# A change to a kernel

A Trainium2 kernel in raw Bass. Each change is traced through the code before it is run; then its result is given, and at the end why.

## The inputs

The reference program's inputs, by name, type and shape:

~~~text
x: float32 [32, 256, 2048]
ctx_4096: float32 [32, 256, 2048]
mask_Bx1x4096_ff1: float32 [32, 1, 2048]
L0_xattn_W_in: float32 [768, 256]
L0_xattn_b_in: float32 [768]
L0_xattn_W_out: float32 [256, 256]
L0_xattn_b_out: float32 [256]
~~~

## The kernel

This version passes the check below. Lines that stand in the diff are not repeated here, as marked.

~~~python
from contextlib import ExitStack
import concourse.bass as bass
from concourse import mybir
F32 = mybir.dt.float32
F32R = mybir.dt.float32r
BF16 = mybir.dt.bfloat16
ALU = mybir.AluOpType
ACT = mybir.ActivationFunctionType
AX_X = mybir.AxisListType.X
P = 128
BATCHES, C, T = 32, 256, 2048
HEADS, DH, CHUNK = 8, 32, 64
HALVES = C // P
ROWS = P // DH
BLOCK = 512
BLOCKS = T // BLOCK
TPB = BLOCK // P
UNIT = 256
# ... lines 19 to 27 stand in the diff
BIG = 2.0 ** 80
def attention_kernel(nc, x, ctx_in, mask, w_in_t, b_in, w_out_t, b_out, out):
    stack = ExitStack()
    with stack:
        def sb(name, shape, dt):
            return stack.enter_context(nc.sbuf_tensor(name, shape, dt))
        def banks(name, n):
            return stack.enter_context(nc.psum_tensor(name, [P, n, 512], F32))
        def sem(name):
            return stack.enter_context(nc.semaphore(name))
        ctx_raw = sb("ctx_raw", [P, BLOCKS, HALVES, BLOCK], F32)
        x_raw = sb("x_raw", [P, 2, HALVES, BLOCK], F32)
        mask_all = sb("mask_all", [P, BLOCKS, BLOCK], F32)
        y = sb("y", [P, HALVES, BLOCKS, BLOCK], F32)
        z = sb("z", [P, 2, HALVES, BLOCK], F32)
        w_hi = sb("w_hi", [P, HALVES, 3 * C], F32R)
        w_lo = sb("w_lo", [P, HALVES, 3 * C], F32R)
        wo_hi = sb("wo_hi", [P, HALVES, C], F32R)
        wo_lo = sb("wo_lo", [P, HALVES, C], F32R)
        b_cols = sb("b_cols", [P, 6], F32)
# ... lines 48 to 71 stand in the diff
        mean_var = sb("mean_var", [P, HALVES, 2], F32)
        var_eps = sb("var_eps", [P, HALVES], F32)
        rstd = sb("rstd", [P, HALVES], F32)
        shift = sb("shift", [P, HALVES], F32)
        w_raw = y[:, 0, :, :].rearrange("p a b -> p (a b)")[:, 0:HALVES * 3 * C].rearrange(
# ... lines 77 to 97 stand in the diff
        q_proj = sem("q_proj")
        k_proj = sem("k_proj")
        v_proj = sem("v_proj")
        out_proj = sem("out_proj")
        q_f_done = sem("q_f_done")
        k_f_done = sem("k_f_done")
        v_done = [sem("v_done0"), sem("v_done1")]
# ... lines 105 to 118 stand in the diff
        added = sem("added")
        stats_done = sem("stats_done")
        mean_done = sem("mean_done")
        rstd_done = sem("rstd_done")
        shift_done = sem("shift_done")
        z_done = sem("z_done")
        block = stack.enter_context(nc.Block())
        def count(B, per, n):
            return B * per + n
        def there(B, n, per):
            return not isinstance(B, int) or 0 <= per * B + n < per * BATCHES
        def unit_there(B, u):
            return there(B, u, UNITS)
        def block_there(B, n):
            return there(B, n, BLOCKS)
        def batch_there(B, n=0):
            return there(B, n, 1)
        def wait(eng, semaphore, value):
            if not (isinstance(value, int) and value <= 0):
                eng.wait_ge(semaphore, value)
        def stays(B):
            return isinstance(B, int) and B == BATCHES
        def normalised(B, j, f):
            return y[:, f, j, :] if stays(B) else z[:, j % 2, f, :]
        def batches(eng, steps):
            steps(-1)
# ... lines 145 to 151 stand in the diff
            steps(BATCHES)
        @block.sync
        def _(sp):
            sp.dma_start(w_raw, w_in_t.rearrange("(h p) n -> p h n", p=P)).then_inc(w_loaded, 16)
# ... lines 156 to 163 stand in the diff
                wait(sp, ctx_lo_done, count(B, 2 * BLOCKS, 2 * (j + 1)))
                sp.dma_start(ctx_raw[:, j, :, :],
                             ctx_in[bass.ds(B + 1, 1), :, j * BLOCK:(j + 1) * BLOCK].rearrange(
                                 "b (f p) t -> p (b f) t", p=P)).then_inc(ctx_loaded[j], 16)
            def load_mask(B, j, ahead):
                if not batch_there(B, ahead):
                    return
                wait(sp, y_done, count(B, 2 * BLOCKS, 2 * (j + 1) + 2 * BLOCKS * (ahead - 1)))
                sp.dma_start(mask_all[:, j, :],
                             mask[bass.ds(B + ahead, 1), :, j * BLOCK:(j + 1) * BLOCK].rearrange(
                                 "b a t -> (b a) t").broadcast_to([P, BLOCK])).then_inc(mask_loaded[j], 16)
            def load_x(B, j):
                if not block_there(B, j):
                    return
                wait(sp, added, count(B, 2 * BLOCKS, 2 * (j - 1)))
                sp.dma_start(x_raw[:, j % 2, :, :],
                             x[bass.ds(B, 1), :, j * BLOCK:(j + 1) * BLOCK].rearrange(
                                 "b (f p) t -> p (b f) t", p=P)).then_inc(x_loaded[j % 2], 16)
            def store(B, j, f):
                if not batch_there(B, -1):
                    return
                sp.wait_ge(z_done, count(B, 2 * BLOCKS, 2 * j + f + 1 - 2 * BLOCKS))
                sp.dma_start(out[bass.ds(B - 1, 1), f * P:(f + 1) * P, j * BLOCK:(j + 1) * BLOCK].rearrange(
                    "b p t -> (b p) t"), normalised(B, j, f)).then_inc(out_stored[j % 2][f], 16)
            def steps(B):
                load_ctx(B, 0)
                load_ctx(B, 1)
                load_mask(B, 2, 0)
                load_x(B, 0)
                load_ctx(B, 2)
                load_mask(B, 3, 0)
                load_x(B, 1)
                for f in range(HALVES):
                    store(B, 0, f)
                load_ctx(B, 3)
                load_x(B, 2)
                load_mask(B, 0, 1)
                for j in (1, 2):
                    for f in range(HALVES):
                        store(B, j, f)
                load_x(B, 3)
                load_mask(B, 1, 1)
                for f in range(HALVES):
                    store(B, 3, f)
            batches(sp, steps)
            for j in range(2):
                for f in range(HALVES):
# ... lines 211 to 224 stand in the diff
                    last = pe.matmul(o_bank[:, 1, f:f + 1], wo_raw[:, h, f * P:(f + 1) * P],
                                     b_cols[:, 4 + h:5 + h], start=(h == 0), stop=(h == 1))
            last.then_inc(pe_const, 1)
            def project_qk(B, n, f, proj, col):
                terms = [(w_hi, ctx_hi), (w_lo, ctx_hi), (w_hi, ctx_lo)]
                for a, (w, c) in enumerate(terms):
                    for h in range(HALVES):
                        last = pe.matmul(proj_bank[:, f, :], w[:, h, col + f * P:col + (f + 1) * P],
                                         c[:, n % 2, h, :], start=(a == 0 and h == 0), stop=(a == 2 and h == 1))
                last.then_inc(proj, 1)
            def project_q(B, n, f):
                if not block_there(B, n):
                    return
                if f == 0:
                    pe.wait_ge(ctx_hi_done, count(B, 2 * BLOCKS, 2 * (n + 1)))
                    pe.wait_ge(ctx_lo_done, count(B, 2 * BLOCKS, 2 * (n + 1)))
                if not isinstance(B, int) or BLOCKS * B + n >= 3:
                    pe.wait_ge(y_done, count(B, 2 * BLOCKS, 2 * (n - 3) + f + 1))
                elif BLOCKS * B + n >= 1:
                    pe.wait_ge(v_done[f], count(B, BLOCKS, n))
                project_qk(B, n, f, q_proj, 0)
            def project_k(B, n, f):
                if not block_there(B, n):
                    return
                pe.wait_ge(q_f_done, count(B, 2 * BLOCKS, 2 * n + f + 1))
                project_qk(B, n, f, k_proj, C)
            def project_v(B, n, f):
                if not block_there(B, n):
                    return
                pe.wait_ge(k_f_done, count(B, 2 * BLOCKS, 2 * n + f + 1))
                for t in range(2):
                    terms = [(ctx_hi, w_hi), (ctx_hi, w_lo), (ctx_lo, w_hi)]
                    for a, (c, w) in enumerate(terms):
                        for h in range(HALVES):
                            tok = (2 * f + t) * P
                            last = pe.matmul(proj_bank[:, f, t * C:(t + 1) * C], c[:, n % 2, h, tok:tok + P],
                                             w[:, h, 2 * C:3 * C], start=(a == 0 and h == 0),
                                             stop=(a == 2 and h == 1))
                last.then_inc(v_proj, 1)
            def project_out(B, m, f):
                if not block_there(B, m):
                    return
                if f == 0:
                    pe.wait_ge(o_lo_done, count(B, UNITS, UPB * (m + 1)))
                if block_there(B, m + 2):
                    pe.wait_ge(v_done[f], count(B, BLOCKS, m + 3))
                else:
                    pe.wait_ge(y_done, count(B, 2 * BLOCKS, 2 * (m - 1) + f + 1))
                terms = [(wo_hi, o_hi), (wo_lo, o_hi), (wo_hi, o_lo)]
                for a, (w, o) in enumerate(terms):
                    for h in range(HALVES):
# ... lines 276 to 306 stand in the diff
                if h == 0:
# ... lines 308 to 314 stand in the diff
                        "p (c k) -> p c k", k=CHUNK).unsqueeze(2)
                    pe.matmul(row_bank[half, r // 2, :], ones_row[r * DH:r * DH + 1, :],
                              masked.broadcast_to([1, CPU, HALVES, CHUNK]), start=True, stop=False,
                              skip_group_check=True)
                for c in range(CPU):
                    tokens = slice(h * UNIT + c * CHUNK, h * UNIT + (c + 1) * CHUNK)
                    for f in range(HALVES):
                        at = (c * HALVES + f) * CHUNK
                        for r in range(ROWS):
                            head = slice(r * DH, (r + 1) * DH)
                            half = slice((r % 2) * CHUNK, (r % 2 + 1) * CHUNK)
                            last = pe.matmul(row_bank[half, r // 2, at:at + CHUNK], q_f[head, j % 2, f, tokens],
# ... lines 327 to 390 stand in the diff
                if part == 0:
                    act.wait_ge(ctx_loaded[n % BLOCKS], count(B, 16, 16 * (n // BLOCKS + 1)))
                    wait(act, v_proj, count(B, 2 * BLOCKS, 2 * (n - 1)))
# ... lines 394 to 432 stand in the diff
                if not block_there(B, n):
                    return
                act.wait_ge(k_proj, count(B, 2 * BLOCKS, 2 * n + f + 1))
                act.activation(k_f[:, n % 2, f, :], proj_bank[:, f, :], ACT.Identity,
                               bias=b_cols[:, 2 + f:3 + f]).then_inc(k_f_done, 1)
            def values(B, n):
                if not block_there(B, n):
                    return
# ... lines 441 to 450 stand in the diff
                if not batch_there(B, -1):
                    return
                if j == 0 and f == 0:
                    act.wait_ge(rstd_done, B)
                    act.wait_ge(shift_done, count(B, 2, 0))
                if not stays(B):
                    wait(act, out_stored[j % 2][f], count(B, 32, 16 * (j // 2) - 32))
                act.activation(normalised(B, j, f), y[:, f, j, :], ACT.Identity, bias=shift[:, f:f + 1],
                               scale=rstd[:, f:f + 1]).then_inc(z_done, 1)
            def steps(B):
# ... lines 461 to 483 stand in the diff
        def _(pool):
            pool.memset(ident[:, :], 0.0).then_inc(pool_const, 1)
            pool.wait_ge(pool_const, 1)
            pool.affine_select(out=ident[:, :], in_=ident[:, :], compare_op=ALU.not_equal, fill=1.0, base=0,
# ... lines 488 to 505 stand in the diff
                pool.wait_ge(ctx_hi_done, count(B, 2 * BLOCKS, 2 * n + part + 1))
                tokens = slice(part * UNIT, (part + 1) * UNIT)
                pool.tensor_tensor(ctx_lo[:, n % 2, :, tokens], ctx_raw[:, n % BLOCKS, :, tokens],
                                   ctx_hi[:, n % 2, :, tokens].bitcast(F32), ALU.subtract).then_inc(ctx_lo_done, 1)
            def add_residual(B, m, f):
                if not block_there(B, m):
                    return
                pool.wait_ge(y_done, count(B, 2 * BLOCKS, 2 * m + f + 1))
                if f == 0:
                    pool.wait_ge(x_loaded[m % 2], count(B, 16 * BLOCKS // 2, 16 * (m // 2 + 1)))
                part = y[:, f, m % BLOCKS, :]
                pool.tensor_tensor(part, part, x_raw[:, m % 2, f, :], ALU.add).then_inc(added, 1)
            def reciprocal_std(B):
                if not batch_there(B, -1):
                    return
                pool.wait_ge(mean_done, count(B, 2, 0))
                pool.tensor_tensor(rstd[:, :], var_eps[:, :], minus_half[:, :], ALU.pow).then_inc(rstd_done, 1)
            def steps(B):
                for u in range(UNITS):
                    j, h = u // UPB, u % UPB
                    if u == 3:
                        reciprocal_std(B)
# ... lines 528 to 564 stand in the diff
                dve.wait_ge(mask_loaded[n % BLOCKS], count(B, 16, 16 * (n // BLOCKS + 1)))
# ... lines 566 to 600 stand in the diff
                    return
# ... lines 602 to 611 stand in the diff
                    return
                dve.wait_ge(out_proj, count(B, 2 * BLOCKS, 2 * m + f + 1))
                if f == 0:
                    dve.wait_ge(mask_loaded[m % BLOCKS], count(B, 16, 16 * (m // BLOCKS + 1)))
                wait(dve, z_done, count(B, 2 * BLOCKS, 2 * (m + 1 - BLOCKS) - 1 + f))
                dve.scalar_tensor_tensor(out=y[:, f, m % BLOCKS, :], in0=proj_bank[:, f, :],
                                         scalar=b_final[:, f:f + 1], in1=mask_all[:, m % BLOCKS, :],
                                         op0=ALU.add, op1=ALU.mult).then_inc(y_done, 1)
            def statistics(B, m):
                if not block_there(B, m):
                    return
                for f in range(HALVES):
                    dve.wait_ge(added, count(B, 2 * BLOCKS, 2 * m + f + 1))
                    dve.bn_stats(stats[:, f, m % BLOCKS, :], y[:, f, m % BLOCKS, :]).then_inc(stats_done, 1)
            def mean_and_variance(B):
                if not batch_there(B, -1):
                    return
                dve.wait_ge(stats_done, count(B, 2 * BLOCKS, 0))
                dve.tensor_copy(var_eps[:, :], stats[:, :, 0, 1])
                for f in range(HALVES):
                    last = dve.bn_aggr(mean_var[:, f, :], stats[:, f, :, :].rearrange("p j s -> p (j s)"))
                last.then_inc(mean_done, 1)
                dve.wait_ge(mean_done, count(B, 2, -1))
                dve.tensor_scalar(var_eps[:, :], mean_var[:, :, 1], EPS, None, ALU.add).then_inc(mean_done, 1)
            def mean_shift(B):
                if not batch_there(B, -1):
                    return
                dve.wait_ge(rstd_done, B)
                dve.tensor_tensor(shift[:, :], mean_var[:, :, 0], rstd[:, :], ALU.mult).then_inc(shift_done, 1)
                dve.wait_ge(shift_done, count(B, 2, -1))
                dve.tensor_scalar(shift[:, :], shift[:, :], -1.0, None, ALU.mult).then_inc(shift_done, 1)
# ... lines 643 to 650 stand in the diff
                        masked_keys(B, j + 1)
                        statistics(B, j - 2)
# ... lines 653 to 663 stand in the diff
    import concourse.bacc as bacc
    from concourse.bass_utils import run_bass_kernel_spmd
    arrays = {
        "x": np.ascontiguousarray(x),
        "ctx": np.ascontiguousarray(ctx_4096),
        "mask": np.ascontiguousarray(mask_Bx1x4096_ff1),
        "w_in_t": np.ascontiguousarray(np.asarray(L0_xattn_W_in).T),
        "b_in": np.ascontiguousarray(np.asarray(L0_xattn_b_in).reshape(-1, P).T),
        "w_out_t": np.ascontiguousarray(np.asarray(L0_xattn_W_out).T),
        "b_out": np.ascontiguousarray(np.asarray(L0_xattn_b_out).reshape(-1, P).T),
    }
    nc = bacc.Bacc("TRN2", target_bir_lowering=False, num_devices=1)
    args = [nc.dram_tensor(name, a.shape, mybir.dt.from_np(a.dtype), kind="ExternalInput").ap()
            for name, a in arrays.items()]
    out = nc.dram_tensor("out", (BATCHES, C, T), F32, kind="ExternalOutput").ap()
    attention_kernel(nc, *args, out)
    return run_bass_kernel_spmd(nc, [arrays], core_ids=[0]).results[0]["out"]
~~~

## The check

Each version is built for the chip and then run in the instruction-level simulator with its race detector on. The run must end, and the outputs must be finite and agree with the reference within bounds. A version can fail by a data race, a semaphore race, a deadlock, NaN or inf, wrong values, a read of memory that it has not written, or a refusal by the build. The simulator fills memory that was never written with NaN and refuses most reads of bytes that still belong to an earlier tile.

## Change 1, to the kernel above

~~~diff
--- before.py
+++ after.py
@@ -19,9 +19,7 @@
 UPB = BLOCK // UNIT
 UNITS = T // UNIT
 CPU = UNIT // CHUNK
-CHUNKS = T // CHUNK
-GROUPS = BATCHES * CHUNKS // P
-VCOLS = DH + 1
+CPB = BLOCK // CHUNK
 SLOTS = CPU * HALVES
 EPS = 1e-5
 SCALE = DH ** -0.5
@@ -48,24 +46,19 @@
         bo_cols = sb("bo_cols", [P, HALVES], F32)
         b_final = sb("b_final", [P, HALVES], F32)
         ident = sb("ident", [P, P], F32)
-        query_diag = sb("query_diag", [P, CHUNK], F32)
-        minus_same_half = sb("minus_same_half", [P, P], F32R)
         ones_row = sb("ones_row", [P, CHUNK], BF16)
-        neg_cols = sb("neg_cols", [P, BATCHES * CHUNKS], F32)
         minus_half = sb("minus_half", [P, HALVES], F32)
-        minus_f = sb("minus_f", [P, P], F32)
         ctx_hi = sb("ctx_hi", [P, 2, HALVES, BLOCK], F32R)
         ctx_lo = sb("ctx_lo", [P, 2, HALVES, BLOCK], F32R)
         q_f = sb("q_f", [P, 2, HALVES, BLOCK], F32)
         k_f = sb("k_f", [P, 2, HALVES, BLOCK], F32)
-        v_f = sb("v_f", [P, 2, UPB, CPU, ROWS, VCOLS], F32)
+        v_f = sb("v_f", [P, 2, CPB, P], F32)
         neg_rows = sb("neg_rows", [P, 2, BLOCK], BF16)
-        key_bias = sb("key_bias", [P, CHUNKS], F32)
-        row_max = sb("row_max", [P, 2, 2 * SLOTS], F32)
-        max_diag = sb("max_diag", [P, 2, 2, SLOTS, CHUNK], F32R)
-        prob = sb("prob", [P, 2, CPU, ROWS, CHUNK], F32)
-        recip = sb("recip", [P, 2, SLOTS], F32)
-        o_norm = sb("o_norm", [P, 2, C], F32)
+        row_max = sb("row_max", [P, 2 * SLOTS], F32)
+        prob = sb("prob", [P, 2, 2, SLOTS, CHUNK], F32)
+        sums = sb("sums", [P, 2 * SLOTS], F32)
+        recip = sb("recip", [P, 2, 2 * SLOTS], F32)
+        prob_t = sb("prob_t", [P, 2, 2, CPU, 2, CHUNK], F32)
         o_hi = sb("o_hi", [P, 2, HALVES, BLOCK], F32R)
         o_lo = sb("o_lo", [P, 2, HALVES, BLOCK], F32R)
         stats = sb("stats", [P, HALVES, BLOCKS, 6], F32)
@@ -77,21 +70,17 @@
             "p (h n) -> p h n", h=HALVES)
         wo_raw = y[:, 0, :, :].rearrange("p a b -> p (a b)")[:, HALVES * 3 * C:HALVES * 4 * C].rearrange(
             "p (h n) -> p h n", h=HALVES)
-        mask_groups = y[:, 1, 0, :].rearrange("p (a k) -> p a k", k=CHUNK)
-        mask_twice = y[:, 1, 1, :].rearrange("p (b k) -> p b k", k=CHUNK)
         proj_bank = banks("proj_bank", 2)
         row_bank = banks("row_bank", 2)
-        col_bank = banks("col_bank", 2)
+        turn_bank = banks("turn_bank", 2)
         o_bank = banks("o_bank", 2)
         w_loaded = sem("w_loaded")
-        groups_loaded = sem("groups_loaded")
         ctx_loaded = [sem(f"ctx_loaded{j}") for j in range(BLOCKS)]
         mask_loaded = [sem(f"mask_loaded{j}") for j in range(BLOCKS)]
         x_loaded = [sem(f"x_loaded{j}") for j in range(2)]
         out_stored = [[sem(f"out_stored{j}{f}") for f in range(HALVES)] for j in range(2)]
         pool_const = sem("pool_const")
         dve_const = sem("dve_const")
-        act_const = sem("act_const")
         pe_const = sem("pe_const")
         ctx_hi_done = sem("ctx_hi_done")
         ctx_lo_done = sem("ctx_lo_done")
@@ -105,14 +94,14 @@
         neg_done = sem("neg_done")
         rows_done = sem("rows_done")
         max_done = sem("max_done")
-        diag_done = sem("diag_done")
-        cols_done = sem("cols_done")
-        key_bias_done = sem("key_bias_done")
+        less_done = sem("less_done")
         exp_done = sem("exp_done")
-        pv_done = sem("pv_done")
+        sums_done = sem("sums_done")
         recip_done = sem("recip_done")
         norm_done = sem("norm_done")
         turned = sem("turned")
+        prob_t_done = sem("prob_t_done")
+        pv_done = sem("pv_done")
         o_hi_done = sem("o_hi_done")
         o_lo_done = sem("o_lo_done")
         y_done = sem("y_done")
@@ -145,7 +134,7 @@
             steps(0)
             steps(1)
             steps(2)
-            with eng.Fori(3, BATCHES - 4, 4) as B:
+            with nc.Fori(3, BATCHES - 4, 4, engines=[eng.engine], hint_back_edge=True) as B:
                 for ahead in range(4):
                     steps(B + ahead)
             steps(BATCHES - 1)
@@ -156,8 +145,6 @@
             sp.dma_start(wo_raw, w_out_t.rearrange("(h p) n -> p h n", p=P)).then_inc(w_loaded, 16)
             sp.dma_start(b_cols[:, :], b_in).then_inc(w_loaded, 16)
             sp.dma_start(bo_cols[:, :], b_out).then_inc(w_loaded, 16)
-            sp.dma_start(mask_groups, mask.rearrange("b a (c k) -> (b a c) k", k=CHUNK)
-                         .rearrange("(g p) k -> p g k", p=P)).then_inc(groups_loaded, 16)
             def load_ctx(B, j):
                 if not batch_there(B, 1):
                     return
@@ -211,14 +198,6 @@
                     sp.wait_ge(out_stored[j][f], 16 * BATCHES * BLOCKS // 2)
         @block.tensor
         def _(pe):
-            for a in range(GROUPS):
-                pe.wait_ge(dve_const, 2 + a)
-                if a >= 1:
-                    pe.wait_ge(act_const, a)
-                if a == 0:
-                    pe.wait_ge(pool_const, 2)
-                pe.transpose(o_bank[:, 0, 0:P], mask_twice[:, (a % 4) * 2:(a % 4) * 2 + 2, :],
-                             ident[:, :]).then_inc(pe_const, 1)
             pe.wait_ge(w_loaded, 64)
             for f in range(HALVES):
                 for h in range(HALVES):
@@ -276,31 +255,7 @@
                         last = pe.matmul(proj_bank[:, f, :], w[:, h, f * P:(f + 1) * P], o[:, m % 2, h, :],
                                          start=(a == 0 and h == 0), stop=(a == 2 and h == 1))
                 last.then_inc(out_proj, 1)
-            def scores_by_column(B, u):
-                if not unit_there(B, u):
-                    return
-                j, h = u // UPB, u % UPB
-                wait(pe, exp_done, count(B, UNITS, u))
-                for c in range(CPU):
-                    tokens = slice(h * UNIT + c * CHUNK, h * UNIT + (c + 1) * CHUNK)
-                    for f in range(HALVES):
-                        at = (c * HALVES + f) * CHUNK
-                        for r in range(ROWS):
-                            head = slice(r * DH, (r + 1) * DH)
-                            half = slice((r % 2) * CHUNK, (r % 2 + 1) * CHUNK)
-                            pe.matmul(col_bank[half, r // 2, at:at + CHUNK], k_f[head, j % 2, f, tokens],
-                                      q_f[head, j % 2, f, tokens], start=(c == 0 and f == 0), stop=False,
-                                      skip_group_check=True)
-            def subtract_max(B, u):
-                if not unit_there(B, u):
-                    return
-                pe.wait_ge(diag_done, count(B, UNITS, u + 1))
-                for b in range(2):
-                    last = pe.matmul(col_bank[:, b, :], minus_same_half[:, :],
-                                     max_diag[:, u % 2, b, :, :].rearrange("p a q -> p (a q)"),
-                                     start=False, stop=True, skip_group_check=True)
-                last.then_inc(cols_done, 1)
-            def scores_by_row(B, u):
+            def scores(B, u):
                 if not unit_there(B, u):
                     return
                 j, h = u // UPB, u % UPB
@@ -308,7 +263,7 @@
                     pe.wait_ge(neg_done, count(B, BLOCKS, j + 1))
                     pe.wait_ge(q_f_done, count(B, 2 * BLOCKS, 2 * (j + 1)))
                     pe.wait_ge(k_f_done, count(B, 2 * BLOCKS, 2 * (j + 1)))
-                wait(pe, max_done, count(B, UNITS, u))
+                wait(pe, less_done, count(B, UNITS, u))
                 for r in range(ROWS):
                     half = slice((r % 2) * CHUNK, (r % 2 + 1) * CHUNK)
                     masked = neg_rows[r * DH:r * DH + 1, j % 2, h * UNIT:(h + 1) * UNIT].rearrange(
@@ -327,64 +282,57 @@
                                              k_f[head, j % 2, f, tokens], start=False,
                                              stop=(c == CPU - 1 and f == 1), skip_group_check=True)
                 last.then_inc(rows_done, 1)
+            def turn(B, u):
+                if not unit_there(B, u):
+                    return
+                wait(pe, prob_t_done, count(B, UNITS, u))
+                pe.wait_ge(norm_done, count(B, UNITS, u + 1))
+                for b in range(2):
+                    for c in range(CPU):
+                        last = pe.transpose(turn_bank[:, b, c * P:(c + 1) * P],
+                                            prob[:, u % 2, b, c * HALVES:(c + 1) * HALVES, :].rearrange(
+                                                "p f k -> p (f k)"), ident[:, :])
+                last.then_inc(turned, 1)
             def probs_times_v(B, u):
                 if not unit_there(B, u):
                     return
                 j, h = u // UPB, u % UPB
-                pe.wait_ge(exp_done, count(B, UNITS, u + 1))
                 pe.wait_ge(v_done[h], count(B, BLOCKS, j + 1))
                 wait(pe, o_lo_done, count(B, UNITS, u))
-                pe.matmul(o_bank[0:CHUNK, 1, 0:1], prob[0:DH, u % 2, 0, 0, :], v_f[0:DH, j % 2, h, 0, 0, 0:1],
-                          start=True, stop=True, skip_group_check=True)
-                for t in range(2):
-                    for a in range(ROWS):
-                        for i in range(2):
-                            keys = slice(i * CHUNK, (i + 1) * CHUNK)
-                            for c in range(2):
-                                at = (t * ROWS + a) * VCOLS
-                                last = pe.matmul(o_bank[c * CHUNK:(c + 1) * CHUNK, i, at:at + VCOLS],
-                                                 prob[keys, u % 2, 2 * t + c, 2 * (a % 2) + a // 2, :],
-                                                 v_f[keys, j % 2, h, 2 * t + c, a, :],
-                                                 start=(t == 0 and a == 0), stop=(t == 1 and a == ROWS - 1),
-                                                 skip_group_check=True)
+                pe.wait_ge(prob_t_done, count(B, UNITS, u + 1))
+                pe.matmul(o_bank[0:DH, 0, h * UNIT:h * UNIT + 1], prob_t[:, u % 2, 0, 0, 0, 0:DH],
+                          prob_t[:, u % 2, 0, 0, 0, 0:1], start=True, stop=True, skip_group_check=True)
+                for c in range(CPU):
+                    tokens = slice(h * UNIT + c * CHUNK, h * UNIT + (c + 1) * CHUNK)
+                    for r in range(ROWS):
+                        for f in range(HALVES):
+                            head = slice(r * DH, (r + 1) * DH)
+                            keys = slice(f * CHUNK, (f + 1) * CHUNK)
+                            last = pe.matmul(o_bank[head, f, tokens], v_f[keys, j % 2, h * CPU + c, head],
+                                             prob_t[keys, u % 2, r // 2, c, r % 2, :], start=True, stop=True,
+                                             skip_group_check=True)
                 last.then_inc(pv_done, 1)
-            def turn(B, u):
-                if not unit_there(B, u):
-                    return
-                pe.wait_ge(norm_done, count(B, UNITS, u + 1))
-                for t in range(2):
-                    for f in range(HALVES):
-                        at = (f * 2 + t) * P
-                        last = pe.transpose(o_bank[:, 0, at:at + P], o_norm[:, t, f * P:(f + 1) * P], ident[:, :])
-                last.then_inc(turned, 1)
-            pe.wait_ge(dve_const, GROUPS + 5)
-            pe.wait_ge(act_const, GROUPS)
-            pe.wait_ge(pool_const, 5)
+            pe.wait_ge(dve_const, 5)
+            pe.wait_ge(pool_const, 4)
             def steps(B):
                 for u in range(UNITS):
                     j, h = u // UPB, u % UPB
-                    scores_by_column(B, u)
-                    scores_by_row(B, u + 1)
-                    subtract_max(B, u)
-                    for f in range(HALVES):
-                        if h == 0:
-                            project_q(B, j + 1, f)
-                        else:
-                            project_v(B, j + 1, f)
-                    probs_times_v(B, u)
+                    scores(B, u + 1)
                     for f in range(HALVES):
                         if h == 0:
                             project_k(B, j + 1, f)
                         else:
                             project_out(B, j - 1, f)
                     turn(B, u)
+                    for f in range(HALVES):
+                        if h == 0:
+                            project_v(B, j + 1, f)
+                        else:
+                            project_q(B, j + 2, f)
+                    probs_times_v(B, u)
             batches(pe, steps)
         @block.scalar
         def _(act):
-            for a in range(GROUPS):
-                act.wait_ge(pe_const, a + 1)
-                act.activation(neg_cols[:, a * P:(a + 1) * P], o_bank[:, 0, 0:P], ACT.Copy,
-                               scale=SCALE).then_inc(act_const, 1)
             def split_ctx(B, n, part):
                 if not block_there(B, n):
                     return
@@ -394,39 +342,34 @@
                 tokens = slice(part * UNIT, (part + 1) * UNIT)
                 act.activation(ctx_hi[:, n % 2, :, tokens], ctx_raw[:, n % BLOCKS, :, tokens],
                                ACT.Copy).then_inc(ctx_hi_done, 1)
-            def biases(B):
-                if not batch_there(B):
-                    return
-                wait(act, exp_done, count(B, UNITS, 0))
-                act.activation(key_bias[:, :], neg_cols[:, bass.ds(B * CHUNKS, CHUNKS)],
-                               ACT.Copy).then_inc(key_bias_done, 1)
-                act.wait_ge(key_bias_done, count(B, 1, 1))
             def exponentials(B, u):
                 if not unit_there(B, u):
                     return
-                act.wait_ge(cols_done, count(B, UNITS, u + 1))
+                act.wait_ge(less_done, count(B, UNITS, u + 1))
+                part = prob[:, u % 2, :, :, :].rearrange("p b a k -> p (b a k)")
+                act.activation(part, part, ACT.Exp, scale=SCALE).then_inc(exp_done, 1)
+            def turned_probs(B, u):
+                if not unit_there(B, u):
+                    return
+                act.wait_ge(turned, count(B, UNITS, u + 1))
                 wait(act, pv_done, count(B, UNITS, u - 1))
-                for c in range(CPU):
-                    cols = slice(c * HALVES * CHUNK, (c + 1) * HALVES * CHUNK)
-                    last = act.activation(prob[:, u % 2, c, :, :].rearrange("p a q -> p (a q)").rearrange(
-                        "p (b n) -> p b n", b=2), col_bank[:, :, cols], ACT.Exp,
-                        bias=key_bias[:, CPU * u + c:CPU * u + c + 1], scale=SCALE)
-                last.then_inc(exp_done, 1)
+                act.activation(prob_t[:, u % 2, :, :, :, :].rearrange("p b c i q -> p (b c i q)"),
+                               turn_bank[:, :, :].rearrange("p b n -> p (b n)"),
+                               ACT.Copy).then_inc(prob_t_done, 1)
             def high_attention(B, u):
                 if not unit_there(B, u):
                     return
                 m, h = u // UPB, u % UPB
-                act.wait_ge(turned, count(B, UNITS, u + 1))
+                act.wait_ge(pv_done, count(B, UNITS, u + 1))
                 if h == 0:
                     wait(act, out_proj, count(B, 2 * BLOCKS, 2 * (m - 1)))
-                act.activation(o_hi[:, m % 2, :, h * UNIT:(h + 1) * UNIT],
-                               o_bank[:, 0, :].rearrange("p (f q) -> p f q", f=HALVES),
-                               ACT.Copy).then_inc(o_hi_done, 1)
+                tokens = slice(h * UNIT, (h + 1) * UNIT)
+                act.activation(o_hi[:, m % 2, :, tokens], o_bank[:, :, tokens], ACT.Copy).then_inc(o_hi_done, 1)
             def queries(B, n, f):
                 if not block_there(B, n):
                     return
                 act.wait_ge(q_proj, count(B, 2 * BLOCKS, 2 * n + f + 1))
-                wait(act, cols_done, count(B, UNITS, UPB * (n - 1)))
+                wait(act, rows_done, count(B, UNITS, UPB * (n - 1)))
                 act.activation(q_f[:, n % 2, f, :], proj_bank[:, f, :], ACT.Identity,
                                bias=b_cols[:, f:f + 1]).then_inc(q_f_done, 1)
             def keys(B, n, f):
@@ -441,10 +384,10 @@
                 act.wait_ge(v_proj, count(B, 2 * BLOCKS, 2 * n + 2))
                 wait(act, pv_done, count(B, UNITS, UPB * (n - 1)))
                 for c in range(2):
-                    for i in range(2):
+                    for f in range(HALVES):
                         src = proj_bank[c * CHUNK:(c + 1) * CHUNK, 1, :].rearrange(
-                            "p (t a i d) -> p t a i d", t=2, a=ROWS, i=2)[:, :, :, i, :]
-                        last = act.activation(v_f[i * CHUNK:(i + 1) * CHUNK, n % 2, 1, c:CPU:2, :, 0:DH], src,
+                            "p (t f d) -> p t f d", t=2, f=HALVES)[:, :, f, :]
+                        last = act.activation(v_f[f * CHUNK:(f + 1) * CHUNK, n % 2, CPU + c:CPB:2, :], src,
                                               ACT.Copy)
                 last.then_inc(v_done[1], 1)
             def normalise(B, j, f):
@@ -461,23 +404,25 @@
                 for u in range(UNITS):
                     j, h = u // UPB, u % UPB
                     high_attention(B, u - 1)
-                    if u == 0:
-                        biases(B)
-                    exponentials(B, u)
-                    split_ctx(B, j + 2, h)
                     if 3 <= u < 3 + BLOCKS:
                         normalise(B, u - 3, 0)
                     if h == 0:
-                        queries(B, j + 1, 0)
-                        queries(B, j + 1, 1)
+                        keys(B, j + 1, 0)
+                    exponentials(B, u + 1)
+                    if h == 0:
+                        keys(B, j + 1, 1)
+                    turned_probs(B, u)
+                    if h == 0:
+                        split_ctx(B, j + 2, 1)
                     else:
-                        values(B, j + 1)
+                        split_ctx(B, j + 3, 0)
                     if 3 <= u < 3 + BLOCKS:
                         normalise(B, u - 3, 1)
                     if h == 0:
-                        keys(B, j + 1, 0)
-                        keys(B, j + 1, 1)
-            act.wait_ge(act_const, GROUPS)
+                        values(B, j + 1)
+                    else:
+                        queries(B, j + 2, 0)
+                        queries(B, j + 2, 1)
             act.wait_ge(w_loaded, 64)
             batches(act, steps)
         @block.gpsimd
@@ -488,18 +433,15 @@
                                pattern=[[-1, P]], channel_multiplier=1).then_inc(pool_const, 1)
             pool.memset(minus_half[:, :], -0.5).then_inc(pool_const, 1)
             pool.memset(ones_row[:, :], 1.0).then_inc(pool_const, 1)
-            pool.memset(v_f[:, :, :, :, :, :], 1.0).then_inc(pool_const, 1)
-            pool.wait_ge(pool_const, 5)
-            pool.wait_ge(dve_const, GROUPS + 5)
-            def diagonal(B, u):
-                if not unit_there(B, u):
-                    return
-                pool.wait_ge(max_done, count(B, UNITS, u + 1))
-                wait(pool, cols_done, count(B, UNITS, u - 1))
-                pool.tensor_tensor(max_diag[:, u % 2, :, :, :].rearrange("p b a q -> p (b a) q"),
-                                   query_diag[:, :].unsqueeze(1).broadcast_to([P, 2 * SLOTS, CHUNK]),
-                                   row_max[:, u % 2, :].unsqueeze(2).broadcast_to([P, 2 * SLOTS, CHUNK]),
-                                   ALU.mult).then_inc(diag_done, 1)
+            pool.wait_ge(pool_const, 4)
+            def divide(B, u):
+                if not unit_there(B, u):
+                    return
+                pool.wait_ge(recip_done, count(B, UNITS, u + 1))
+                part = prob[:, u % 2, :, :, :].rearrange("p b a k -> p (b a) k")
+                pool.tensor_tensor(part, part,
+                                   recip[:, u % 2, :].unsqueeze(2).broadcast_to([P, 2 * SLOTS, CHUNK]),
+                                   ALU.mult).then_inc(norm_done, 1)
             def low_ctx(B, n, part):
                 if not block_there(B, n):
                     return
@@ -528,37 +470,22 @@
                     if h == 0:
                         add_residual(B, j - 2, 0)
                         add_residual(B, j - 2, 1)
-                    diagonal(B, u + 1)
-                    low_ctx(B, j + 2, h)
+                        low_ctx(B, j + 2, 1)
+                    else:
+                        low_ctx(B, j + 3, 0)
+                    divide(B, u + 1)
             batches(pool, steps)
         @block.vector
         def _(dve):
-            dve.memset(minus_f[:, :], 0.0).then_inc(dve_const, 1)
-            dve.wait_ge(groups_loaded, 16)
-            for a in range(GROUPS):
-                if a >= 4:
-                    dve.wait_ge(pe_const, a - 3)
-                dve.tensor_scalar(mask_twice[:, (a % 4) * 2:(a % 4) * 2 + 2, :],
-                                  mask_groups[:, a, :].unsqueeze(1).broadcast_to([P, 2, CHUNK]),
-                                  0.0, -BIG, ALU.is_le, ALU.mult).then_inc(dve_const, 1)
-            dve.wait_ge(dve_const, GROUPS + 1)
-            for r in range(2):
-                rows = slice(r * CHUNK, (r + 1) * CHUNK)
-                last = dve.memset(minus_f[rows, rows], -1.0)
-            last.then_inc(dve_const, 1)
-            dve.wait_ge(dve_const, GROUPS + 2)
-            dve.tensor_copy(minus_same_half[:, :], minus_f[:, :])
-            dve.wait_ge(pool_const, 2)
-            dve.tensor_tensor(query_diag[:, :], ident[:, 0:CHUNK], ident[:, CHUNK:P], ALU.add)
             dve.wait_ge(w_loaded, 64)
-            dve.tensor_copy(w_hi[:, :, :], w_raw)
+            dve.tensor_copy(w_hi[:, :, :], w_raw).then_inc(dve_const, 1)
             dve.tensor_copy(wo_hi[:, :, :], wo_raw).then_inc(dve_const, 1)
-            dve.wait_ge(dve_const, GROUPS + 3)
-            dve.tensor_tensor(w_lo[:, :, :], w_raw, w_hi[:, :, :].bitcast(F32), ALU.subtract)
+            dve.wait_ge(dve_const, 2)
+            dve.tensor_tensor(w_lo[:, :, :], w_raw, w_hi[:, :, :].bitcast(F32), ALU.subtract).then_inc(dve_const, 1)
             dve.tensor_tensor(wo_lo[:, :, :], wo_raw, wo_hi[:, :, :].bitcast(F32), ALU.subtract).then_inc(dve_const, 1)
-            dve.wait_ge(pe_const, GROUPS + 1)
+            dve.wait_ge(pe_const, 1)
             dve.tensor_tensor(b_final[:, :], o_bank[:, 1, 0:HALVES], bo_cols[:, :], ALU.add).then_inc(dve_const, 1)
-            dve.wait_ge(dve_const, GROUPS + 5)
+            dve.wait_ge(dve_const, 5)
             def masked_keys(B, n):
                 if not block_there(B, n):
                     return
@@ -566,35 +493,33 @@
                 wait(dve, rows_done, count(B, UNITS, UPB * (n - 1)))
                 dve.tensor_scalar(neg_rows[:, n % 2, :], mask_all[:, n % BLOCKS, :], 0.0, -BIG, ALU.is_le,
                                   ALU.mult).then_inc(neg_done, 1)
-            def row_maxima(B, u):
+            def less_maximum(B, u):
                 if not unit_there(B, u):
                     return
                 dve.wait_ge(rows_done, count(B, UNITS, u + 1))
-                wait(dve, diag_done, count(B, UNITS, u - 1))
-                dve.tensor_reduce(row_max[:, u % 2, :],
-                                  row_bank[:, :, :].rearrange("p b (a k) -> p (b a) k", k=CHUNK),
-                                  AX_X, ALU.max).then_inc(max_done, 1)
-            def divide(B, u):
-                if not unit_there(B, u):
-                    return
-                dve.wait_ge(pv_done, count(B, UNITS, u + 1))
-                heads = o_bank[:, :, 0:SLOTS * VCOLS].rearrange("p i (a v) -> p i a v", v=VCOLS)
-                dve.reciprocal(recip[:, :, :].unsqueeze(3), heads[:, :, :, DH:VCOLS]).then_inc(recip_done, 1)
-                dve.wait_ge(recip_done, count(B, UNITS, u + 1))
-                wait(dve, turned, count(B, UNITS, u))
-                dve.tensor_tensor(
-                    o_norm[:, :, :].rearrange("p t c -> p (t c)").rearrange("p (s i d) -> p i s d", i=2, d=DH),
-                    heads[:, :, :, 0:DH],
-                    recip[:, :, :].unsqueeze(3).broadcast_to([P, 2, SLOTS, DH]),
-                    ALU.mult).then_inc(norm_done, 1)
+                banks = row_bank[:, :, :].rearrange("p b (a k) -> p (b a) k", k=CHUNK)
+                dve.tensor_reduce(row_max[:, :], banks, AX_X, ALU.max).then_inc(max_done, 1)
+                wait(dve, turned, count(B, UNITS, u - 1))
+                dve.wait_ge(max_done, count(B, UNITS, u + 1))
+                dve.tensor_tensor(prob[:, u % 2, :, :, :].rearrange("p b a k -> p (b a) k"), banks,
+                                  row_max[:, :].unsqueeze(2).broadcast_to([P, 2 * SLOTS, CHUNK]),
+                                  ALU.subtract).then_inc(less_done, 1)
+            def reciprocal_sums(B, u):
+                if not unit_there(B, u):
+                    return
+                dve.wait_ge(exp_done, count(B, UNITS, u + 1))
+                dve.tensor_reduce(sums[:, :], prob[:, u % 2, :, :, :].rearrange("p b a k -> p (b a) k"),
+                                  AX_X, ALU.add).then_inc(sums_done, 1)
+                wait(dve, norm_done, count(B, UNITS, u - 1))
+                dve.wait_ge(sums_done, count(B, UNITS, u + 1))
+                dve.reciprocal(recip[:, u % 2, :], sums[:, :]).then_inc(recip_done, 1)
             def low_attention(B, u):
                 if not unit_there(B, u):
                     return
                 m, h = u // UPB, u % UPB
                 dve.wait_ge(o_hi_done, count(B, UNITS, u + 1))
                 tokens = slice(h * UNIT, (h + 1) * UNIT)
-                dve.tensor_tensor(o_lo[:, m % 2, :, tokens],
-                                  o_bank[:, 0, :].rearrange("p (f q) -> p f q", f=HALVES),
+                dve.tensor_tensor(o_lo[:, m % 2, :, tokens], o_bank[:, :, tokens],
                                   o_hi[:, m % 2, :, tokens].bitcast(F32), ALU.subtract).then_inc(o_lo_done, 1)
             def values(B, n):
                 if not block_there(B, n):
@@ -602,10 +527,10 @@
                 dve.wait_ge(v_proj, count(B, 2 * BLOCKS, 2 * n + 1))
                 wait(dve, pv_done, count(B, UNITS, UPB * (n - 1) - 1))
                 for c in range(2):
-                    for i in range(2):
+                    for f in range(HALVES):
                         src = proj_bank[c * CHUNK:(c + 1) * CHUNK, 0, :].rearrange(
-                            "p (t a i d) -> p t a i d", t=2, a=ROWS, i=2)[:, :, :, i, :]
-                        last = dve.tensor_copy(v_f[i * CHUNK:(i + 1) * CHUNK, n % 2, 0, c:CPU:2, :, 0:DH], src)
+                            "p (t f d) -> p t f d", t=2, f=HALVES)[:, :, f, :]
+                        last = dve.tensor_copy(v_f[f * CHUNK:(f + 1) * CHUNK, n % 2, c:CPU:2, :], src)
                 last.then_inc(v_done[0], 1)
             def output(B, m, f):
                 if not block_there(B, m):
@@ -643,8 +568,8 @@
             def steps(B):
                 for u in range(UNITS):
                     j, h = u // UPB, u % UPB
+                    less_maximum(B, u + 1)
                     low_attention(B, u - 1)
-                    row_maxima(B, u + 1)
                     if u == 3:
                         mean_shift(B)
                     if h == 0:
@@ -653,11 +578,11 @@
                         if u == 2:
                             mean_and_variance(B)
                     else:
-                        values(B, j + 1)
-                    divide(B, u)
-                    if h == 1:
                         output(B, j - 1, 0)
                         output(B, j - 1, 1)
+                    reciprocal_sums(B, u + 1)
+                    if h == 0:
+                        values(B, j + 1)
             batches(dve, steps)
 def kernel(x, ctx_4096, mask_Bx1x4096_ff1, L0_xattn_W_in, L0_xattn_b_in, L0_xattn_W_out, L0_xattn_b_out):
     import numpy as np
~~~

### Trace

1. Hunks in order.
- Constants: `CHUNKS`, `GROUPS`, `VCOLS` go; `CPB` = 8 comes. UPB = 2, UNITS = 8, CPU = 4, SLOTS = 8.
- SBUF: new shapes for `v_f`, `row_max`, `prob`, `recip`; new `sums`, `prob_t`; the diagonal, bias and `o_norm` buffers go.
- PSUM: `col_bank` becomes `turn_bank`, still 8 banks; mask views and two semaphores go.
- Semaphores: `less_done`, `sums_done`, `prob_t_done` added.
- Loop: `eng.Fori` becomes `nc.Fori(..., engines=[eng.engine], hint_back_edge=True)`.
- SP and PE prologue: mask load and mask transposes go.
- PE: `scores` waits on `less_done`; new `turn`, new `probs_times_v`, new order.
- ACT: in-place exp, `turned_probs`, `high_attention` on both `o_bank` banks, `values` layout, new order.
- Pool: `divide` replaces `diagonal`; the `dve_const` wait goes.
- DVE: prologue recounted; `less_maximum`, `reciprocal_sums`, new order.

2. Prologue counts. `pool_const`: memset, affine_select, `minus_half`, `ones_row` give 4, and `pe.wait_ge(pool_const, 4)` matches. `dve_const` has five increments and is waited at 2 and 5. `pe_const` has one increment, waited at 1. Pool lost its `dve_const` wait, which kept it off `y` while the weights sat there. Pool first touches `y` in `add_residual` after `y_done`, and DVE raises that only after `dve.wait_ge(dve_const, 5)`. Closed.

3. Deadlock at B = -1? Guards admit unit u+1 = 8 at u = 7, and blocks n ≥ 4.
- u=3: ACT `split_ctx` (block 0, part 0); Pool `low_ctx` follows on `ctx_hi_done` ≥ 1.
- u=4: part 1 of block 0; both counts reach 2.
- u=5: PE `project_q` block 0 needs both at -8+10 = 2, met. ACT then splits block 1 part 0 (`v_proj` wait value -8+8 = 0, skipped) and runs `queries`.
- u=6: `project_k` and `keys`, `project_v` and `values` for block 0; DVE `masked_keys` comes before.
- u=7: `scores` unit 0, then `project_q` block 1 on `v_done[f]` ≥ 1 and ctx counts 4, supplied at u=6. DVE `less_maximum`, ACT exp, DVE sums, Pool `divide` each wait on value 1, produced in that order.
Every wait has its producer earlier in a free stream.

4. Steady state, B = 5, u = 2 (global unit 42). PE: `scores` 43 needs `less_done` ≥ 43, from DVE step u=1. `project_k` block 2 needs `queries` from ACT step 1. `turn` 42 needs `prob_t_done` ≥ 42 and `norm_done` ≥ 43, both from step 1. `project_v` needs ACT `keys`, which sit around exp 43; that needs DVE `less_maximum` 43, waiting on `rows_done` ≥ 44 and `turned` ≥ 42, both issued earlier on PE. `probs_times_v` 42 needs `o_lo_done` ≥ 42 from `low_attention(u-1)`, second in DVE's step, after ACT's first item. At u = 3, `project_out` m=0 needs `v_done` ≥ 20+3, values of block 2 from step 2. `project_q` n=3 needs `y_done` ≥ 40+f+1, from `output(B, 0, f)` in DVE step 3, after `out_proj`. No cycle. The last batch: `project_out` m=2 takes the `y_done` branch, and at B = 32 u=0 and u=1 finish unit 255 and block 127.

5. `proj_bank[f]` ownership: q, k, v, out, q. Each writer waits for the previous reader: `q_f_done`, `k_f_done`, `v_done[f]`, `y_done` of block n-3, whose output was projected in the same step. At global block 2, `v_done[f]` ≥ 2 covers block 1's values. One engine at a time holds each bank.

6. `row_bank`, `row_max`, `sums`. `scores` u waits `less_done` ≥ u, the subtract of unit u-1, which itself followed the reduce. The next reduce overwrites `row_max` after `rows_done` ≥ u+2, which PE raises only behind `less_done` ≥ u+1: ordered by semaphore. Is the next write of `sums` ordered after the previous reciprocal? It waits on exp u+1. At odd steps other than u = 3, DVE waits on `out_proj`, and PE has not yet passed `turn`, so no chain through `norm_done` exists there. This is a write after a read on VectorE with other instructions between. The Trainium skill, "PSUM — Partial Sum Buffer", states that queue is strict FIFO, and the stale cases in "VectorE: DVE Perf Modes" are read-after-write. Every read-after-write here has its wait (`max_done`, `sums_done`). Small residual doubt.

7. `prob` slot u%2: DVE writes after `turned` ≥ u-1 (the transpose of u-2); exp after `less_done`; sum after `exp_done`; Pool after `recip_done`; PE after `norm_done`. `recip` is rewritten after `norm_done` ≥ u-1. The chain holds.

8. `turn_bank`, `prob_t`, `o_bank`. PE rewrites `turn_bank` after `prob_t_done` ≥ u; ACT reads after `turned` ≥ u+1 and writes `prob_t` after `pv_done` ≥ u-1. `o_bank`: PE, then ACT on `pv_done`, then DVE on `o_hi_done`, then PE on `o_lo_done` ≥ u. `b_final`'s read of bank 1 precedes PE's `dve_const` ≥ 5 wait.

9. Row tiles in `probs_times_v`. f=0 uses partitions 0:64 into bank 0, f=1 uses 64:128 into bank 1: different row tiles, different banks, as the PSUM warning on row tiles asks. The leading matmul spans all 128 rows and writes `o_bank[0:32, 0, h*256]`; c=0, r=0, f=0 overwrites that column with `start=True`. Every matmul is its own group, so clearing bits loses no data. Each unit writes all 128 partitions × 256 columns of both banks before ACT reads.

10. Layout. `row_bank` partitions are (r%2, query), bank r//2, slot c*2+f, so head = 4f+r. The transpose of slots 2c, 2c+1 gives partitions (f, key), columns (r%2, query) at `c*P`. The copy maps to `prob_t[p, b, c, i, q]`: 2·4·2·64 = 1024 columns, two banks. `prob_t[keys, u%2, r//2, c, r%2, :]` is [64 keys, 64 queries]. `v_f`: bank 0 holds tokens 0:256 as (t, C), chunk 2t+c at partitions c*64; `c:CPU:2` gives chunks c, c+2; ACT uses `CPU + c:CPB:2`. Channel half f goes to partitions f*64, column r*32+d. `v_f[keys, ., h*CPU+c, head]` is [64, 32], so the output is [32, 64] at partitions r*32 of bank f, channel f*128+r*32+d, as `o_hi[:, ., h, :]` expects. Output start partitions 0/32/64/96 are legal column tiles.

11. Values. The mask enters the scores once, through `neg_rows` (-2^80). exp(SCALE·(s-max)) ≤ 1 and each sum ≥ 1; a fully masked chunk gives uniform finite weights. Pool touches SBUF only; DVE takes one PSUM input.

12. Double buffers. `split_ctx` n waits `v_proj` ≥ 2(n-1), all of block n-2; `ctx_lo` inherits it through `ctx_hi_done`. `queries` n waits `rows_done` ≥ 2(n-1), and `keys` follows through `q_f_done`. DVE `values` waits for the h=0 unit of block n-2, the only reader of chunks 0:4.

13. Space: about 189 KiB, with `prob` and `prob_t` 8 KiB each against roughly 15 KiB removed; below 208 KiB. On `nc.Fori` and its keywords the Trainium skill does not say.

14. No fault follows from the printed lines. The riskiest new access is PE's write into `o_bank`, closed by `wait(pe, o_lo_done, count(B, UNITS, u))` and the bank-per-f split. Left open are the same-engine rewrite of `sums` and the loop form. The version should pass.

Verdict before the run: it passes the check (chance of passing: 72 in 100).

### Result

The version passed the check. It also gave the right result on a Trainium2 chip.

## Why change 1 passed

A near version failed with a data race:

~~~text
PsumBankConflict: PSUM bank conflict (core 0): PE WRITE(o_bank) and the earlier DVE READ(o_bank) both use PSUM bank 6, partitions 0-31, and nothing orders them: the earlier instruction is DVE instruction #26 and engine PE is only synchronized with DVE instructions through #25.
Prior Instruction I-10591 : DVE TensorTensor wait:S[o_hi_done]>=1 out=[dt.float32r@o_lo_set:[[2048, 128], [512, 2], [1, 256]]] in=[dt.float32@o_bank_set:[[1024, 128], [512, 2], [1, 256]], dt.float32@o_hi_set:[[2048, 128], [512, 2], [1, 256]]] op=AluOpType.subtract  update:S[o_lo_done]++1
[cut]
~~~

From that version to this one:

~~~diff
--- before.py
+++ after.py
@@ -299,6 +299,8 @@
                 j, h = u // UPB, u % UPB
                 pe.wait_ge(v_done[h], count(B, BLOCKS, j + 1))
-                wait(pe, o_lo_done, count(B, UNITS, u - 1))
+                wait(pe, o_lo_done, count(B, UNITS, u))
                 pe.wait_ge(prob_t_done, count(B, UNITS, u + 1))
+                pe.matmul(o_bank[0:DH, 0, h * UNIT:h * UNIT + 1], prob_t[:, u % 2, 0, 0, 0, 0:DH],
+                          prob_t[:, u % 2, 0, 0, 0, 0:1], start=True, stop=True, skip_group_check=True)
                 for c in range(CPU):
                     tokens = slice(h * UNIT + c * CHUNK, h * UNIT + (c + 1) * CHUNK)
~~~

The tightest place is `o_bank`. After the change `probs_times_v` writes both banks, and `high_attention` (ACT) and `low_attention` (DVE) read `o_bank[:, :, tokens]` in both. Units alternate halves, `h * UNIT` = 0 or 256, so by address unit u only has to wait for the reads of unit u-2. The near version did that: `count(B, UNITS, u - 1)`. At global unit 1 the value is 0 and `wait` emits nothing, while DVE may still be reading unit 0.

That read is I-10591, the subtract on `o_hi_done>=1`, pattern `[512, 2], [1, 256]`. The message names the bank, 6, and partitions 0-31, not the columns; the PE write is not named and is likely unit 1's first matmul, `o_bank[0:32, 0, 256:320]`, on other columns.

The rule is in the message and in the Trainium skill, "PSUM — Partial Sum Buffer", which agree that two engines in one bank and 32-partition quadrant collide; the skill adds that disjoint columns collide too, so the guard is by bank. `wait(pe, o_lo_done, count(B, UNITS, u))` supplies it: PE waits for DVE's read of unit u-1, which follows ACT's through `o_hi_done`. The added one-column matmul brings no wait of its own; a version with the wait corrected and without it is not run.

The trace in hindsight. Steps 8 and 14 decided it, naming `o_lo_done` ≥ u, though without noting that consecutive units use disjoint columns.

Away from u = 3, step 6 is right that "no chain through `norm_done` exists there". PE issues `scores` u+1 after `turn` u-1, which waits `norm_done` ≥ u; DVE waits `rows_done` ≥ u+2, so by these waits only the reciprocal of u-1 is ordered through `norm_done` before later writes. The same-parity `recip` is closed; at odd steps too, `sums` against reciprocal u is ordered by DVE's own wait on `max_done` ≥ u+2, raised by a reduce that it issues after reciprocal u. Step 13's "about 189 KiB" is false: the printed `sb(...)` lines come to 150680 bytes, about 147 KiB, still below 208 KiB. Its "roughly 15 KiB removed" holds: `neg_cols` 4096, `max_diag` 8192, `o_norm` 2048, masks 1280, `key_bias` 128 bytes give 15744, plus `v_f` 8448 to 8192.

The runs settle `nc.Fori` and the `sums` rewrite for these inputs.

To carry over. When successive units write alternating column halves of one PSUM bank, count the writer's wait against the last reader of the bank, not the last reader of the same columns. Evaluate the wait value at the first trips, where a helper may drop a value of 0.
